# A change to a kernel

A Trainium2 kernel in Tile. Each change is traced through the code before it is run; then its result is given, and at the end why.

## The kernel

This version passes the check below. Parts that the changes do not touch are left out, as marked.

~~~python
import math
from contextlib import ExitStack
import numpy as np
import concourse.bass as bass
import concourse.tile as tile
from concourse import mybir
from concourse._compat import with_exitstack
from concourse.masks import make_identity
F32 = mybir.dt.float32
BF16 = mybir.dt.bfloat16
I32 = mybir.dt.int32
AF = mybir.ActivationFunctionType
ALU = mybir.AluOpType
AX = mybir.AxisListType
PSUM = bass.MemoryType.PSUM
ENG = mybir.EngineType
P = 128
T = 256
PLANS = (2, 6)
def _blocks(B, L):
    return 2 ** int(math.log2(B * L // T) + 1)
def _slots(B, L, NE):
    whole = 2 * B * L // T - _planned(PLANS[1] - 1, L, NE)
    order = []
    for i in range(whole):
        order.append((2, i))
        if i < NE - 1:
            order.append((1, i))
    return order
def _planned(b, L, NE):
    return (2 * (b + 1) * L - NE * (T - 1) + T - 1) // T
def _consts(B, L, NE):
    p = np.arange(P)[:, None]
    block = 1 + np.arange(NE) * _blocks(B, L)
    slots = _slots(B, L, NE)
    slot = np.zeros((P, 3))
    for i, (size, k) in enumerate(slots):
        slot[i] = (2 * k, 0, 1) if size == 2 else (0, k, 0)
    rows = {
        "tri": (p < np.arange(P)[None, :]),
        "region": T * block[None, :] + 0 * p,
# ... lines 42 to 71 left out
):
    nc = tc.nc
    B, L, D = x.shape
    E = owT.shape[0]
    NE = wr.shape[1]
    F = (we.shape[2] * P) // (2 * P + 1)
    NFC = F // P
    NT = L // P
    NEC = E // P
    BW = 2 * L - P
    EPS = 1e-5
    N = B * L
    J = T // P
    BLOCKS = _blocks(B, L)
    SH = int(math.log2(T))
    PAY = D + 1
    const = ctx.enter_context(tc.tile_pool(name="const", bufs=1))
    io = ctx.enter_context(tc.tile_pool(name="io", bufs=3))
    work = ctx.enter_context(tc.tile_pool(name="work", bufs=2))
    small = ctx.enter_context(tc.tile_pool(name="small", bufs=3))
    dram = ctx.enter_context(
        tc.tile_pool(name="dram", bufs=1, space=bass.MemoryType.DRAM)
    )
    ps = ctx.enter_context(tc.tile_pool(name="ps", bufs=4, space=PSUM))
    ps_h = ctx.enter_context(tc.tile_pool(name="ps_h", bufs=2, space=PSUM))
    ps_f = ctx.enter_context(tc.tile_pool(name="ps_f", bufs=2, space=PSUM))
    runs = [[], [(None, None)]]
    def pool(ins, group=None):
        if group is None or group != runs[1][-1][0]:
            runs[0], runs[1] = runs[1], []
        for _, other in runs[0]:
            if other is None:
                continue
            tc.add_manual_dep(
                ins.ins,
                other.name,
                mybir.DependencyInfo(
                    mybir.DependencyClass.NoSync, mybir.DependencyReason.DATA
                ),
                reason="order",
            )
        runs[1].append((group, ins.ins))
        return ins
    def ordered(ins, after):
        for other in after:
            tc.add_manual_dep(
                ins,
                other.name,
                mybir.DependencyInfo(
                    mybir.DependencyClass.Sync, mybir.DependencyReason.DATA
                ),
                reason="all of the rows",
            )
    side = []
    def drip(n):
        while n > 0 and side:
            if next(side[0], side) is side:
                side.pop(0)
            else:
                n -= 1
    def drip_all():
        drip(1 << 30)
    grouped = {"rows": [], "ys": []}
    def apart(ins, group, after=(), beside=()):
        if grouped[group]:
            tc.declare_no_dep(
                ins, group=group, keep=[*after, *beside], reason="other rows"
            )
        tc.add_to_no_dep_group(group, ins)
        grouped[group].append(ins)
        ordered(ins, after)
    x1_all = const.tile([P, B * NT, D], F32, name="x1_all")
    def load_x(b):
        t = x1_all[:, b * NT : (b + 1) * NT, :]
        nc.sync.dma_start(t, x[b].rearrange("(c p) d -> p c d", p=P))
        return t
    nc.scalar.preload_act_table(AF.Silu)
    xs = [load_x(0)]
    uv_sb = const.tile([D, uvT.shape[1]], F32, name="uv_sb")
    nc.sync.dma_start(uv_sb, uvT)
    g_sb = const.tile([P, 1], F32, name="g_sb")
    nc.sync.dma_start(g_sb, g.to_broadcast([P, 1]))
    xs.append(load_x(1))
    gb_sb = const.tile([P, 8], F32, name="gb_sb")
    nc.sync.dma_start(gb_sb, gbcols)
    cos_sb = work.tile([P, L], F32, tag="sc", name="cos_sb")
    nc.sync.dma_start(cos_sb, cosT)
    sin_sb = work.tile([P, L], F32, tag="sc", name="sin_sb")
    nc.sync.dma_start(sin_sb, sinT)
    bias_sb = const.tile([P, BW], F32, name="bias_sb")
    nc.sync.dma_start(bias_sb, rel)
    rs_sb = const.tile([P, D], F32, name="rs_sb")
    nc.sync.dma_start(rs_sb, res_scale.to_broadcast([P, D]))
    for b in range(2, B):
        xs.append(load_x(b))
    rb1 = const.tile([P, NE, NFC], F32, name="rb1")
    nc.sync.dma_start(rb1, b1T)
    ow_sb = const.tile([P, NEC, D], F32, name="ow_sb")
    nc.sync.dma_start(ow_sb, owT.rearrange("(c p) d -> p c d", p=P))
    fgb_sb = const.tile([P, 2], F32, name="fgb_sb")
    nc.sync.dma_start(fgb_sb, fgb)
    wr_sb = const.tile([D, NE], F32, name="wr_sb")
    nc.sync.dma_start(wr_sb, wr)
    br_sb = const.tile([P, NE], F32, name="br_sb")
    nc.sync.dma_start(br_sb, br.to_broadcast([P, NE]))
    cst_sb = const.tile([P, cst.shape[1]], F32, name="cst_sb")
    nc.sync.dma_start(cst_sb, cst)
    ids_sb = const.tile([P, N // P, 2], I32, name="ids_sb")
    nc.sync.dma_start(ids_sb, ids)
    b2_sb = const.tile([NE, D], F32, name="b2_sb")
    nc.sync.dma_start(b2_sb, b2)
    def cc(name):
        at, n = consts[name]
        return cst_sb[:, at : at + n]
    ident = const.tile([P, P], F32, name="ident")
    make_identity(nc, ident)
    ones = const.tile([P, P], F32, name="ones")
    nc.vector.memset(ones, 1.0)
    ones_bf = const.tile([P, P], BF16, name="ones_bf")
    nc.vector.memset(ones_bf, 1.0)
    seen0 = const.tile([P, NE], BF16, name="seen0")
    nc.vector.memset(seen0, 0.0)
    mhalf = const.tile([P, 2 * B * NT], F32, name="mhalf")
    nc.vector.memset(mhalf, -0.5)
    WE_BUFS = 7
    no_rows = const.tile([P, NT, PAY], F32, name="no_rows")
    pool(nc.gpsimd.memset(no_rows, 0.0))
    pool(nc.gpsimd.memset(no_rows[:, :, D:].bitcast(I32), 2 * N))
    rows = dram.tile([T + NE * BLOCKS * T, PAY], F32, name="rows")
    by_expert = rows[T:, :].rearrange("(e r) d -> e r d", e=NE)
    ys = dram.tile([2 * N, D], F32, name="ys")
    lg_all = const.tile([P, B * NT, NE], F32, name="lg_all")
    mv_all = const.tile([P, B * NT, 2], F32, name="mv_all")
    top_all = const.tile([P, 2, B * NT], F32, name="top_all")
    gc = const.tile([P, 2, L], F32, name="gc")
    gs = const.tile([P, 2, L], F32, name="gs")
    gb = const.tile([P, 2, L], F32, name="gb")
    def rope_tables(j):
        nc.vector.tensor_scalar(gc[:, j], cos_sb, gb_sb[:, j : j + 1], None, ALU.mult)
        nc.vector.tensor_scalar(
            gs[:, j], sin_sb, gb_sb[:, 2 + j : 3 + j], None, ALU.mult
        )
        nc.vector.tensor_scalar(
            gb[:, j], cos_sb, gb_sb[:, 4 + j : 5 + j], None, ALU.mult
        )
        nc.vector.scalar_tensor_tensor(
            gb[:, j], sin_sb, gb_sb[:, 6 + j : 7 + j], gb[:, j], ALU.mult, ALU.add
        )
    def moments(mv, src, name):
        st = small.tile([P, NT, 6], F32, tag="st", name=f"st_{name}")
        for c in range(NT):
            nc.vector.bn_stats(st[:, c, :], src[:, c, :])
            drip(1)
        for c in range(NT):
            nc.vector.bn_aggr(mv[:, c, :], st[:, c, :])
    norms = {}
    mv_a = const.tile([P, B * NT, 2], F32, name="mv_a")
    def attention_norms(batches):
        at, n = batches[0] * NT, len(batches) * NT
        mean, var = mv_a[:, at : at + n, 0], mv_a[:, at : at + n, 1]
        name = f"n{batches[0]}"
        sc = const.tile([P, 2, n], F32, name=f"sc_{name}")
# ... lines 234 to 239 left out
        of = const.tile([P, 2, n], F32, name=f"of_{name}")
# ... lines 241 to 247 left out
    def scaled(dst, src, scale, offset):
        for c in range(NT):
            nc.scalar.activation(
                dst[:, c],
                src(c),
                AF.Identity,
                bias=offset[:, c : c + 1],
                scale=scale[:, c : c + 1],
            )
    A = [dict() for _ in range(B)]
    def normed(b):
        sc, of = norms[b]
        xn = work.tile([P, NT, D], F32, tag="xn", name=f"xn_{b}")
        scaled(xn, lambda c: xs[b][:, c, :], sc[:, 1], of[:, 1])
        A[b]["xn"] = xn
    def lined(b):
        sc, of = norms[b]
        xl = work.tile([P, NT, D], F32, tag="xl", name=f"xl_{b}")
        scaled(xl, lambda c: xs[b][:, c, :], sc[:, 0], of[:, 0])
        A[b]["xl"] = xl
    def residual(b):
        xr = work.tile([P, NT, D], F32, tag="xr", name=f"xr_{b}")
        pool(
            nc.gpsimd.tensor_tensor(
                xr,
                A[b]["xl"],
                rs_sb.unsqueeze(1).to_broadcast([P, NT, D]),
                ALU.mult,
            )
        )
        pool(nc.gpsimd.tensor_tensor(xr, xr, xs[b], ALU.add))
        A[b]["xr"] = xr
    def transposed(src, name, home=ps, tag="ps"):
        pt = home.tile([P, L], F32, tag=tag, name=f"pt_{name}")
        for c in range(NT):
            nc.tensor.transpose(pt[:, c * P : (c + 1) * P], src(c), ident)
        return pt
    def turned(b):
        pt = transposed(lambda c: A[b]["xn"][:, c, :], f"a{b}")
        xnT = work.tile([P, L], F32, tag="xnT", name=f"xnT_{b}")
        nc.scalar.copy(xnT, pt)
        A[b]["xnT"] = xnT
    def projected(b, col, name):
        pp = ps.tile([P, L], F32, tag="ps", name=name)
        nc.tensor.matmul(
            pp, uv_sb[:, col : col + P], A[b]["xnT"], start=True, stop=True
        )
        return pp
    def base(b):
        pb = projected(b, 2 * E, f"pb_{b}")
        bT = work.tile([P, L], F32, tag="bT", name=f"bT_{b}")
        nc.scalar.activation(bT, pb, AF.Silu)
        bsT = work.tile([P, L], F32, tag="bsT", name=f"bsT_{b}")
        h = P // 2
        nc.scalar.activation(bsT[:h], pb[h:], AF.Silu)
        nc.scalar.activation(bsT[h:], pb[:h], AF.Silu)
        A[b].update(bT=bT, bsT=bsT)
    def values(b):
        v = work.tile([P, NT, E], F32, tag="v", name=f"v_{b}")
        for h in range(NT // 2):
            pv = ps.tile([P, 2, E], F32, tag="ps", name=f"pv_{b}_{h}")
            for c in range(2):
                at = (2 * h + c) * P
                nc.tensor.matmul(
                    pv[:, c, :],
                    A[b]["xnT"][:, at : at + P],
                    uv_sb[:, E : 2 * E],
                    start=True,
                    stop=True,
                )
            nc.scalar.activation(v[:, 2 * h : 2 * h + 2, :], pv, AF.Silu)
        A[b]["v"] = v
    def gates(b):
        u = work.tile([P, NEC, L], F32, tag="u", name=f"u_{b}")
        for c in range(NEC):
            pu = projected(b, c * P, f"pu_{b}_{c}")
            nc.scalar.activation(u[:, c, :], pu, AF.Silu)
        A[b]["u"] = u
    def roped(b):
        def both(t):
            return t.unsqueeze(1).to_broadcast([P, 2, L])
        t = work.tile([P, 2, L], F32, tag="rope_t", name=f"rope_t_{b}", bufs=1)
        r = work.tile([P, 2, L], F32, tag="rope", name=f"rope_{b}")
        for o, x0, x1, op in (
            (r, both(A[b]["bT"]), gc, ALU.mult),
            (t, both(A[b]["bsT"]), gs, ALU.mult),
            (r, r, t, ALU.add),
            (r, r, gb, ALU.add),
        ):
            nc.vector.tensor_tensor(o, x0, x1, op)
            drip(2)
        A[b].update(q=r[:, 0], k=r[:, 1])
    def scores(b):
        q, k = A[b]["q"], A[b]["k"]
        kern = work.tile([P, NT, L], F32, tag="kern", name=f"kern_{b}")
        for jt in range(NT):
            psc = ps.tile([P, L], F32, tag="ps", name=f"psc_{b}_{jt}")
            nc.tensor.matmul(
                psc, k[:, jt * P : (jt + 1) * P], q, start=True, stop=True
            )
            t = work.tile([P, L], F32, tag="sc", name=f"sc_{b}_{jt}")
            if jt < 2:
                at = L - P - jt * P
                nc.vector.tensor_tensor(t, psc, bias_sb[:, at : at + L], ALU.add)
                drip(1)
                nc.vector.scalar_tensor_tensor(
                    kern[:, jt, :], t, 0.0, t, ALU.max, ALU.mult
                )
                drip(1)
            else:
                nc.scalar.activation(t, psc, AF.Relu, bias=bias_sb[:, 0:1])
                nc.scalar.activation(kern[:, jt, :], t, AF.Square)
        A[b]["kern"] = kern
    def mixed(b, c):
        v, kern = A[b]["v"], A[b]["kern"]
        if c == 0:
            A[b]["ua"] = work.tile([P, NEC, L], F32, tag="ua", name=f"ua_{b}")
        pav = ps.tile([P, L], F32, tag="ps", name=f"pav_{b}_{c}")
        for jt in range(NT):
            nc.tensor.matmul(
                pav,
                v[:, jt, c * P : (c + 1) * P],
                kern[:, jt, :],
                start=(jt == 0),
                stop=(jt == NT - 1),
            )
        A[b][f"pav{c}"] = pav
    def gated(b, c):
        nc.vector.scalar_tensor_tensor(
            A[b]["ua"][:, c, :],
            A[b][f"pav{c}"],
            1.0 / P,
            A[b]["u"][:, c, :],
            ALU.mult,
            ALU.mult,
        )
    def merged(b):
        po = ps_h.tile([P, NT, D], F32, tag="ph", name=f"pout_{b}")
        for it in range(NT):
            for c in range(NEC):
                nc.tensor.matmul(
                    po[:, it, :],
                    A[b]["ua"][:, c, it * P : (it + 1) * P],
                    ow_sb[:, c, :],
                    start=(c == 0),
                    stop=(c == NEC - 1),
                )
        x1 = x1_all[:, b * NT : (b + 1) * NT, :]
        nc.vector.tensor_tensor(x1, po, A[b]["xr"], ALU.add)
        A[b]["x1"] = x1
    def over_experts(t):
        return t.unsqueeze(2).to_broadcast([P, NT, NE])
    def over_tokens(t):
        return t.unsqueeze(1).to_broadcast([P, NT, NE])
    s_all = const.tile([P, B, 2, NT], F32, name="s_all")
    o_all = const.tile([P, B, 2, NT], F32, name="o_all")
    def route_moments(b):
        mv = mv_all[:, b * NT : (b + 1) * NT, :]
        moments(mv, A[b]["x1"], f"r{b}")
        s, o = s_all[:, b], o_all[:, b]
        nc.vector.tensor_scalar(
            s[:, 0], mv[:, :, 1], 1.0 + EPS, EPS * EPS, ALU.mult, ALU.add
        )
        nc.vector.tensor_scalar(s[:, 1], mv[:, :, 1], EPS, None, ALU.add)
        flat = s.rearrange("p k n -> p (k n)")
        pool(nc.gpsimd.tensor_tensor(flat, flat, mhalf[:, : 2 * NT], ALU.pow))
        A[b].update(s=s, o=o, mean=mv[:, :, 0])
    def payload_scales(b):
        s, o = A[b]["s"], A[b]["o"]
        nc.vector.scalar_tensor_tensor(
            o[:, 0], A[b]["mean"], -1.0, s[:, 0], ALU.mult, ALU.mult
        )
    def payload(b):
        s, o = A[b]["s"][:, 0], A[b]["o"][:, 0]
        pay = work.tile([P, NT, 2, PAY], F32, tag="pay", name=f"pay_{b}")
        scaled(
            pay[:, :, :, :D],
            lambda c: A[b]["x1"][:, c, :].unsqueeze(1).to_broadcast([P, 2, D]),
            s,
            o,
        )
        nc.vector.tensor_copy(
            pay[:, :, :, D].bitcast(I32), ids_sb[:, b * NT : (b + 1) * NT, :]
        )
        A[b]["pay"] = pay
    def route_turned(b):
        pt = transposed(lambda c: A[b]["pay"][:, c, 0, :D], f"f{b}", ps_f, "pf")
        xT = work.tile([P, L], F32, tag="xnT", name=f"fxT_{b}")
        nc.scalar.activation(
            xT, pt, AF.Identity, bias=fgb_sb[:, 1:2], scale=fgb_sb[:, 0:1]
        )
        A[b]["fxT"] = xT
    def logits(b):
        pl = ps_f.tile([P, NT, NE], F32, tag="pf", name=f"pl_{b}")
        for c in range(NT):
            nc.tensor.matmul(
                pl[:, c, :],
                A[b]["fxT"][:, c * P : (c + 1) * P],
                wr_sb,
                start=True,
                stop=True,
            )
        A[b]["pl"] = pl
    seen = [seen0]
    def choose(b):
# ... lines 453 to 455 left out
        one = small.tile([P, 2, NT, NE], F32, tag="one", name=f"one_{b}")
        def first_max(t, k):
            m = top_all[:, k, b * NT : (b + 1) * NT]
            nc.vector.tensor_reduce(m, t, AX.X, ALU.max)
            yield
            o = one[:, k]
# ... lines 462 to 465 left out
            at = small.tile([P, NT], F32, tag=f"top{k}", name=f"top{k}_{b}")
# ... lines 467 to 471 left out
        rest = small.tile([P, NT, NE], F32, tag="rest", name=f"rest_{b}")
# ... lines 473 to 475 left out
        mask = small.tile([P, NT, NE], BF16, tag="mask", name=f"mask_{b}")
        nc.vector.tensor_tensor(mask, one[:, 0], one[:, 1], ALU.add)
        A[b].update(one=one, mask=mask)
        yield
    def ranked(b):
        while "mask" not in A[b]:
            drip(1)
        mask = A[b]["mask"]
        A[b]["seen"] = seen[-1]
        pr = ps_f.tile([P, NT, NE], F32, tag="pf", name=f"pr_{b}")
        nc.tensor.matmul(pr, tri_bf, mask, start=True, stop=False)
        for c in range(1, NT):
            nc.tensor.matmul(
                pr[:, c:, :], ones_bf, mask[:, : NT - c, :], start=False, stop=False
            )
        nc.tensor.matmul(
            pr, ones_bf, over_tokens(A[b]["seen"]), start=False, stop=True
        )
        A[b]["pr"] = pr
    def placed(b):
        place = small.tile([P, NT, NE], F32, tag="place", name=f"place_{b}")
        nc.vector.tensor_tensor(place, A[b]["pr"], over_tokens(cc("region")), ALU.add)
        one = A[b]["one"]
        nc.vector.tensor_tensor(
            one, one, place.unsqueeze(1).to_broadcast([P, 2, NT, NE]), ALU.mult
        )
        at = small.tile([P, 2 * NT], I32, tag="at", name=f"at_{b}")
        with nc.allow_low_precision("whole numbers under 2^24"):
            nc.vector.tensor_reduce(
                at, one.rearrange("p k c e -> p (k c) e"), AX.X, ALU.add
            )
        A[b]["at"] = at
    def count(b):
        n = small.tile([P, NE], F32, tag="n", name=f"n_{b}")
        nc.vector.tensor_reduce(
            n, A[b]["mask"].rearrange("p c e -> p e c"), AX.X, ALU.add
        )
        s = small.tile([P, NE], BF16, tag="seen", name=f"seen_{b}", bufs=4)
        nc.vector.tensor_tensor(s, n, A[b]["seen"], ALU.add)
        seen.append(s)
    def dispatch(b, chunks=range(NT)):
        at, pay = A[b]["at"], A[b]["pay"]
        for c in chunks:
            for k in range(2):
                i = pool(
                    nc.gpsimd.indirect_dma_start(
                        out=rows[:, :],
                        out_offset=bass.IndirectOffsetOnAxis(
                            ap=at[:, k * NT + c : k * NT + c + 1], axis=0
                        ),
                        in_=pay[:, c, k, :],
                        in_offset=None,
                    ),
                    "rows",
                ).ins
                apart(i, "rows", fills[: b + 2])
    ext = const.tile([P, 4, NE], F32, name="ext")
    nc.vector.memset(ext[:, 0], 0.0)
    old = const.tile([P, 2, NE], F32, name="old")
    def counted(b):
        pn = ps_f.tile([P, NE], F32, tag="pf", name=f"pn_{b}")
        nc.tensor.matmul(pn, ones_bf, seen[b + 1], start=True, stop=True)
        n = small.tile([P, NE], F32, tag="pn", name=f"count_{b}")
        nc.vector.tensor_copy(n, pn)
        A[b]["pn"] = n
    def blocks(b, dst, more):
        ni = small.tile([P, NE], I32, tag="ni", name=f"n_int_{b}_{more}")
        nc.vector.tensor_scalar(ni, A[b]["pn"], float(more), None, ALU.add)
        yield
        nc.vector.tensor_scalar(ni, ni, SH, None, ALU.arith_shift_right)
        yield
        nc.vector.tensor_scalar(dst, ni, 2.0, None, ALU.mult)
        yield
    def over(t, n):
        return t.unsqueeze(1).to_broadcast([P, n, NE])
    def ends(name, n, last):
        taken = ext[:, 0]
        if n > 1:
            part = ext[:, 1:n]
            nc.vector.tensor_tensor(part, old[:, : n - 1], over(last, n - 1), ALU.min)
            yield
            nc.vector.tensor_tensor(part, part, over(taken, n - 1), ALU.max)
            yield
    def table(name, n, at, end, halves):
        first = small.tile([P, n], F32, tag="first", name=f"first_{name}")
        nc.vector.tensor_tensor(first, end, halves[0], ALU.subtract)
        yield
        what = small.tile([P, n], F32, tag="what", name=f"what_{name}")
        nc.vector.tensor_tensor(what, halves[1], first, ALU.subtract)
        yield
        mine = small.tile([P, n], F32, tag="mine", name=f"mine_{name}")
# ... lines 567 to 572 left out
        where = const.tile([P, 1], I32, name=f"where_{name}")
# ... lines 574 to 577 left out
    def summed(name, n, halves):
        end = small.tile([P, n], F32, tag="end", name=f"end_{name}")
        nc.vector.tensor_tensor_scan(
            end, cc("ones")[:, :n], halves, 0.0, ALU.mult, ALU.add
        )
        yield
        return end
    def plan(b, K):
        n = min(max(b - 2, 1), 3)
        yield from blocks(b, ext[:, n], 0)
        yield from ends(b, n, ext[:, n])
        taken = ext[:, 0]
        halves = small.tile([P, n, NE], F32, tag="halves", name=f"halves_{b}")
        nc.vector.tensor_tensor(halves, ext[:, 1 : n + 1], ext[:, :n], ALU.subtract)
        yield
        at = small.tile([P, n, NE], F32, tag="from", name=f"from_{b}")
        nc.vector.tensor_tensor(at, ext[:, :n], over(cc("half"), n), ALU.add)
        yield
        flat = [t.rearrange("p k e -> p (k e)") for t in (halves, at)]
        end = yield from summed(b, n * NE, flat[0])
        where, first = yield from table(b, n * NE, cc("step"), end, flat)
        nc.vector.tensor_scalar(first, first, -1.0, 2.0 * K, ALU.mult, ALU.add)
        yield
        nc.vector.tensor_scalar(first, first, 0.0, None, ALU.max)
        yield
        nc.vector.tensor_tensor(first, first, flat[0], ALU.min)
        yield
        for k in range(n):
            nc.vector.tensor_tensor(
                taken, taken, first[:, k * NE : (k + 1) * NE], ALU.add
            )
            yield
        return where
    def touched(b):
        yield from blocks(b, old[:, b - 3], T - 1)
    def last_plan(z):
        n = 5 * NE
        halves = const.tile([P, 5, NE], F32, name="halves_last")
        at = const.tile([P, 5, NE], F32, name="from_last")
        ni = small.tile([P, NE], I32, tag="ni", name="n_int_last")
# ... lines 618 to 621 left out
        single = small.tile([P, NE], F32, tag="single", name="single")
# ... lines 623 to 651 left out
        slot = cc("slot")
        t = small.tile([P, 3], F32, tag="slot", name="slot_last")
        all_, own, v = (t[:, i : i + 1] for i in range(3))
# ... lines 655 to 673 left out
        where, _ = yield from table("last", n, v, end, flat)
        return where
    fills = []
    def fill(lo, hi):
# ... lines 678 to 684 left out
        for b in range(lo, hi):
            i = nc.sync.dma_start(
# ... lines 687 to 690 left out
                .unsqueeze(1)
                .to_broadcast([P, NE, NT * PAY]),
            ).ins
            new.append(i)
        for i in new:
            tc.add_to_no_dep_group("rows", i)
            grouped["rows"].append(i)
            fills.append(i)
    acc = const.tile([P, NFC, D], F32, name="c_parts")
    c_total = const.tile([P, D], F32, name="c_total")
    W = {}
    def own_load(e):
        w = io.tile([P, we.shape[2]], F32, tag="we", name=f"wo_{e}", bufs=WE_BUFS)
        nc.sync.dma_start(w, we[e])
        W[e] = w
    def own_part(e):
        z = acc
        if e > 0:
            z = work.tile([P, NFC, D], F32, tag="z", name=f"z_{e}", bufs=1)
        pool(
            nc.gpsimd.tensor_tensor(
                z,
                W.pop(e)[:, F : 2 * F].rearrange("p (c d) -> p c d", d=D),
                rb1[:, e, :].unsqueeze(2).to_broadcast([P, NFC, D]),
                ALU.mult,
            )
        )
        if e > 0:
            pool(nc.gpsimd.tensor_tensor(acc, acc, z, ALU.add))
    def own_terms():
        pt = ps_f.tile([P, D], F32, tag="pf", name="pc_total")
        for c in range(NFC):
            nc.tensor.matmul(pt, ones, acc[:, c], start=(c == 0), stop=False)
        nc.tensor.matmul(pt, ones[:NE], b2_sb, start=False, stop=True)
        nc.vector.tensor_copy(c_total, pt)
    S = {}
    writes = []
    def step_loads(s, plan_of, i, size, after):
        half = nc.sync.value_load(
            plan_of[i : i + 1, 0:1], min_val=0, max_val=2 * NE * BLOCKS - 2
        )
        e = (half >> int(math.log2(2 * BLOCKS))).with_bounds(min_val=0, max_val=NE - 1)
        w = io.tile([P, we.shape[2]], F32, tag="we", name=f"we_{s}", bufs=WE_BUFS)
        nc.sync.dma_start(w, we[bass.ds(e, 1)].rearrange("o p f -> (o p) f"))
        xs_t = io.tile([P, J, PAY], F32, tag="xs", name=f"xs_{s}", bufs=11)[:, :size]
        load = nc.sync.dma_start(
            xs_t,
            rows[bass.ds(half * P, size * P), :].rearrange("(p j) d -> p j d", j=size),
        )
        apart(load.ins, "rows", after)
        S[s] = dict(xs=xs_t, w=w, size=size)
    def step_turned(s):
        n = S[s]["size"]
        px = ps_f.tile([P, n * P], F32, tag="pf", name=f"px_{s}")
        for j in range(n):
            nc.tensor.transpose(
                px[:, j * P : (j + 1) * P], S[s]["xs"][:, j, :D], ident
            )
        xT = work.tile([P, n * P], F32, tag=f"xT{n}", name=f"xT_{s}")
        nc.scalar.activation(
            xT, px, AF.Identity, bias=fgb_neg[:, 1:2], scale=fgb_neg[:, 0:1]
        )
        b1 = S[s]["w"][:, 2 * F :]
        m = small.tile([P, 2, NFC], F32, tag="m", name=f"m_{s}")
        nc.scalar.activation(m[:, 0], b1, AF.Relu, scale=-1.0)
        nc.scalar.activation(m[:, 1], b1, AF.Relu)
        S[s].update(xT=xT, m=m)
    def step_hidden(s, parts=1):
        w, m, n = S[s]["w"], S[s]["m"], S[s]["size"] * P
        h = work.tile([P, NFC, n], F32, tag=f"h{n}", name=f"h_{s}")
        size = n // parts
        for k in range(parts):
            at = slice(k * size, (k + 1) * size)
            for i in range(NFC // 2):
                home, tag = (ps, "ps") if state["free"] else (ps_h, "ph")
                ph = home.tile([P, 2, size], F32, tag=tag, name=f"ph_{s}_{k}_{i}")
                for c in range(2 * i, 2 * i + 2):
                    nc.tensor.matmul(
                        ph[:, c % 2, :],
                        w[:, c * P : (c + 1) * P],
                        S[s]["xT"][:, at],
                        start=True,
                        stop=True,
                    )
                for c in range(2 * i, 2 * i + 2):
                    nc.vector.scalar_tensor_tensor(
                        h[:, c, at],
                        ph[:, c % 2, :],
                        m[:, 0, c : c + 1],
                        m[:, 1, c : c + 1].to_broadcast([P, size]),
                        ALU.add,
                        ALU.min,
                    )
                    drip(state["rate"])
            S[s]["h"] = h
            yield
    def step_out(s, parts=1):
        w, h, n = S[s]["w"], S[s]["h"], S[s]["size"]
        y = io.tile([P, n, D], F32, tag=f"y{n}", name=f"y_{s}", bufs=7 if n > 1 else 4)
        size = n // parts
        for k in range(parts):
            home, tag = (ps_h, "ph") if state["free"] else (ps_f, "pf")
            py = home.tile([P, size, D], F32, tag=tag, name=f"py_{s}_{k}")
            for j in range(size):
                at = k * size + j
                for c in range(NFC):
                    nc.tensor.matmul(
                        py[:, j, :],
                        h[:, c, at * P : (at + 1) * P],
                        w[:, F + c * P : F + (c + 1) * P],
                        start=(c == 0),
                        stop=(c == NFC - 1),
                    )
            nc.vector.tensor_tensor(
                y[:, k * size : (k + 1) * size],
                c_total.unsqueeze(1).to_broadcast([P, size, D]),
                py,
                ALU.subtract,
            )
            drip(state["rate"])
            S[s]["y"] = y
            step_sent(s, range(k * size, (k + 1) * size))
            yield
    def step_sent(s, blocks):
        if state["hold"]:
            held_back.append((s, blocks))
            return
        y = S[s]["y"]
        for j in blocks:
            i = pool(
                nc.gpsimd.indirect_dma_start(
                    out=ys[:, :],
                    out_offset=bass.IndirectOffsetOnAxis(
                        ap=S[s]["xs"][:, j, D:].bitcast(I32), axis=0
                    ),
                    in_=y[:, j, :],
                    in_offset=None,
                    bounds_check=2 * N - 1,
                    oob_is_err=False,
                ),
                "ys",
            ).ins
            apart(i, "ys")
            writes.append(i)
    sc_all = const.tile([P, 2, B * NT], F32, name="scores")
    def softmax():
        n = B * NT
        p = const.tile([P, n, NE], F32, name="probs")
        m = top_all[:, 0]
        nc.vector.tensor_tensor(
            p, lg_all, m.unsqueeze(2).to_broadcast([P, n, NE]), ALU.subtract
        )
        s = sc_all
        nc.vector.tensor_tensor(s[:, 1], top_all[:, 1], m, ALU.subtract)
        yield
        nc.scalar.activation(p, p, AF.Exp)
        nc.scalar.activation(s[:, 1], s[:, 1], AF.Exp)
        yield
        nc.vector.tensor_reduce(s[:, 0], p, AX.X, ALU.add)
        nc.vector.reciprocal(s[:, 0], s[:, 0])
        nc.vector.tensor_tensor(s[:, 1], s[:, 1], s[:, 0], ALU.mult)
        yield
    def rest_scales():
        nc.vector.scalar_tensor_tensor(
            o_all[:, :, 1],
            mv_all[:, :, 0].rearrange("p (b c) -> p b c", b=B),
            -1.0,
            s_all[:, :, 1],
            ALU.mult,
            ALU.mult,
        )
        nc.vector.tensor_scalar(s_all[:, :, 1], s_all[:, :, 1], 1.0, None, ALU.add)
    def rest_of(b):
        x1 = A[b]["x1"]
        scaled(x1, lambda c: x1[:, c, :], A[b]["s"][:, 1], A[b]["o"][:, 1])
    by_token = ys[:, :].rearrange("(p n k) d -> p n k d", p=P, k=2)
    reads = []
    def combined(b, after):
        tag = ("v", "u", "ua", "pay")[b % 4]
        y = work.tile([P, NT, 2, D], F32, tag=tag, name=f"Y_{b}")
        i = nc.sync.dma_start(y, by_token[:, b * NT : (b + 1) * NT]).ins
        apart(i, "ys", after, reads)
        reads.append(i)
        A[b]["Y"] = y
    def finished(b):
        y, x1 = A[b]["Y"], A[b]["x1"]
        for c in range(NT):
            at = b * NT + c
            nc.scalar.activation(
                y[:, c, 1, :], y[:, c, 1, :], AF.Copy, scale=sc_all[:, 1, at : at + 1]
            )
            nc.vector.scalar_tensor_tensor(
                x1[:, c, :],
                y[:, c, 0, :],
                sc_all[:, 0, at : at + 1],
                x1[:, c, :],
                ALU.mult,
                ALU.add,
            )
        nc.vector.tensor_tensor(x1, x1, y[:, :, 1, :], ALU.add)
    def stored(b):
        nc.sync.dma_start(out[b].rearrange("(c p) d -> p c d", p=P), A[b]["x1"])
    state = dict(s=0, loaded=0, turned=0, rate=1, free=False, hold=False)
    todo = []
    def more_steps(which, sizes, after):
        for i, size in enumerate(sizes):
            todo.append((which, i, size, after))
    AHEAD = 5
    def load_steps(upto):
        while state["loaded"] < min(upto, len(todo)):
            s = state["loaded"]
            step_loads(s, *todo[s])
            state["loaded"] += 1
    def turn_step(s):
        if s == state["turned"] and s < len(todo):
            step_turned(s)
            state["turned"] += 1
    held_back = []
    def unit(mid=None, hold=False, rate=1):
        s = state["s"]
        state.update(rate=rate, hold=hold)
        load_steps(s + 1 + AHEAD)
        if s < len(todo):
            turn_step(s)
            for _ in step_hidden(s):
                pass
        turn_step(s + 1)
        if mid:
            mid()
        if s > 0:
            for _ in step_out(s - 1):
                pass
        state["s"] += 1
    def last_unit():
        s = NSTEPS - 1
        for _ in zip(step_hidden(s, 2), step_out(s - 1, 2)):
            pass
        for _ in step_out(s, 2):
            pass
    def send_held():
        state["hold"] = False
        for s, blocks in held_back:
            step_sent(s, blocks)
        held_back.clear()
    plans = {
        b: _planned(b, L, NE) - (_planned(b - 1, L, NE) if b > PLANS[0] else 0)
        for b in range(*PLANS)
    }
    slots = _slots(B, L, NE)
    n_first = sum(plans.values())
    NSTEPS = n_first + len(slots)
    def held(blocks):
        return n_first + blocks + NE - 1
    old_done = {3: held(NE + 1), 4: held(5 * 2 * L // T + NE - n_first)}
    with tc.manual_schedule(engines={ENG.PE, ENG.Activation, ENG.DVE, ENG.SP}):
        tri_bf = const.tile([P, P], BF16, name="tri_bf")
        fgb_neg = const.tile([P, 2], F32, name="fgb_neg")
        def norm(b):
            moments(mv_a[:, b * NT : (b + 1) * NT, :], xs[b], f"a{b}")
        norm(0)
        first = attention_norms([0])
# ... lines 952 to 958 left out
        norms_of = {}
        for group in ([2, 3], [4, 5], [6, 7]):
            norms_of[group[0]] = attention_norms(group)
        rope_tables(0)
        rope_tables(1)
# ... lines 964 to 971 left out
        def chosen(b):
            side.insert(0, choose(b))
            drip(1)
        def route_end(b):
            placed(b)
            count(b)
            dispatch(b)
        def made_plan(b):
            counted(b)
            def chain():
                if b in (3, 4):
                    yield from touched(b)
                after = list(grouped["rows"])
                if b in plans:
                    where = yield from plan(b, plans[b])
                    more_steps(where, [2] * plans[b], after)
                if b == B - 1:
                    where = yield from last_plan(b)
                    more_steps(where, [size for size, _ in slots], after)
            side.append(chain())
        for i in range(B):
            if i != 1:
                turned(i)
            if i > 5:
                turn_step(state["s"])
            if i == 0:
                normed(1)
# ... lines 999 to 1011 left out
            if i > 1:
                payload(i - 2)
            if i - 3 in plans:
                made_plan(i - 3)
            if i != 1:
                roped(i)
            if i > 6:
                unit()
            if i > 0:
                mixed(i - 1, 1)
# ... lines 1022 to 1077 left out
        made_plan(a - 1)
        state["free"] = True
        def last_merged():
            merged(z)
            route_moments(z)
            logits(a)
            side.insert(0, choose_and_scale())
            drip(1)
        def choose_and_scale():
            for n, _ in enumerate(choose(a)):
                if n == 6:
                    payload_scales(z)
                yield
        def last_payload():
            payload(z)
        def routed(b):
            ranked(b)
            route_end(b)
        def last_logits():
            logits(z)
            chosen(z)
        def last_routed():
            routed(z)
            send_held()
        unit(last_merged, rate=0)
        unit(last_payload, rate=3)
        unit(lambda: routed(a), hold=True)
        route_turned(z)
        unit(last_logits, hold=True)
        unit(rate=3, hold=True)
        unit(last_routed, rate=2)
        drip_all()
        unit(lambda: made_plan(z), rate=4)
        unit(rate=4)
        unit(rate=4)
        drip_all()
        while state["s"] < n_first:
            unit()
        rest_scales()
        probs = softmax()
        b, k, ready = 0, 0, {}
        while state["s"] < NSTEPS - 1:
            unit()
            s = state["s"]
            for i in old_done:
                if s == old_done[i] + 1:
                    ready[i] = list(writes)
            next(probs, None)
            if b < B and s > 21:
                rest_of(b)
                b += 1
            if s == old_done[3] + 2:
                for i in range(4):
                    combined(i, ready[3])
            if s == old_done[4] + 2:
                combined(4, ready[4])
            if s == old_done[3] + 4:
                finished(k)
                k += 1
        last_unit()
        for i in range(5, B):
            combined(i, writes)
        for i in range(k):
            stored(i)
        for i in range(k, B):
            finished(i)
            stored(i)
def _rope_tables(L, S):
    half = S // 2
    inv_freq = (10000.0 ** (np.arange(half) / half)).astype(np.float32)
    angle = np.arange(L, dtype=np.float32)[None, :] * inv_freq[:, None]
    cos = np.cos(angle.astype(np.float64)).astype(np.float32)
    sin = np.sin(angle.astype(np.float64)).astype(np.float32)
    return np.concatenate([cos, cos]), np.concatenate([-sin, sin])
def kernel(
    L0_attn_x,
# ... lines 1154 to 1168 left out
):
    import concourse.bacc as bacc
    from concourse.bass_utils import run_bass_kernel_spmd
    B, L, D = L0_attn_x.shape
    S = L0_attn_gamma.shape[1]
    NE, F = L0_ffn_b1.shape
    swap = np.r_[S // 2 : S, 0 : S // 2]
    gamma, beta = np.asarray(L0_attn_gamma).T, np.asarray(L0_attn_beta).T
    at = np.arange(P)[:, None] - np.arange(2 * L - P)[None, :] + 2 * L - 1 - P
    at = np.minimum(at, L0_attn_w_rel.shape[0] - 1)
# ... lines 1179 to 1207 left out
    args = [
        nc.dram_tensor(n, a.shape, mybir.dt.from_np(a.dtype), kind="ExternalInput").ap()
        for n, a in arrays.items()
    ]
    args.append(nc.dram_tensor("out_x", (B, L, D), F32, kind="ExternalOutput").ap())
# ... lines 1213 to 1217 left out
~~~

## The check

Each version is built for the chip and then run in the instruction-level simulator with its race detector on. The run must end, and the outputs must be finite and agree with the reference within bounds. A version can fail by a data race, a semaphore race, a deadlock, NaN or inf, wrong values, a read of memory that it has not written, or a refusal by the build. The simulator fills memory that was never written with NaN and refuses most reads of bytes that still belong to an earlier tile. Tile gives a tile its slot at its first write; tiles of one tag take their slots in the order in which the code first writes them, while other ready work may be reordered; a deadlock over slots is found when the kernel is built.

## Change 1, to the kernel above

~~~diff
--- before.py
+++ after.py
@@ -1,5 +1,6 @@
 import math
 from contextlib import ExitStack
+from functools import partial
 import numpy as np
 import concourse.bass as bass
 import concourse.tile as tile
@@ -131,6 +132,18 @@
                 n -= 1
     def drip_all():
         drip(1 << 30)
+    waiting = {"rows": [], "ys": []}
+    def scatter(group):
+        i = waiting[group].pop(0)()
+        return i
+    def pace(ins):
+        for group in ("rows", "ys"):
+            if waiting[group]:
+                ordered(scatter(group), [ins.ins])
+                return
+    def scatter_all(group, leave=0):
+        while len(waiting[group]) > leave:
+            scatter(group)
     grouped = {"rows": [], "ys": []}
     def apart(ins, group, after=(), beside=()):
         if grouped[group]:
@@ -334,7 +347,9 @@
             (r, r, t, ALU.add),
             (r, r, gb, ALU.add),
         ):
-            nc.vector.tensor_tensor(o, x0, x1, op)
+            ins = nc.vector.tensor_tensor(o, x0, x1, op)
+            if o is r:
+                pace(ins)
             drip(2)
         A[b].update(q=r[:, 0], k=r[:, 1])
     def scores(b):
@@ -350,8 +365,10 @@
                 at = L - P - jt * P
                 nc.vector.tensor_tensor(t, psc, bias_sb[:, at : at + L], ALU.add)
                 drip(1)
-                nc.vector.scalar_tensor_tensor(
-                    kern[:, jt, :], t, 0.0, t, ALU.max, ALU.mult
+                pace(
+                    nc.vector.scalar_tensor_tensor(
+                        kern[:, jt, :], t, 0.0, t, ALU.max, ALU.mult
+                    )
                 )
                 drip(1)
             else:
@@ -373,7 +390,7 @@
             )
         A[b][f"pav{c}"] = pav
     def gated(b, c):
-        nc.vector.scalar_tensor_tensor(
+        ins = nc.vector.scalar_tensor_tensor(
             A[b]["ua"][:, c, :],
             A[b][f"pav{c}"],
             1.0 / P,
@@ -381,6 +398,7 @@
             ALU.mult,
             ALU.mult,
         )
+        pace(ins)
     def merged(b):
         po = ps_h.tile([P, NT, D], F32, tag="ph", name=f"pout_{b}")
         for it in range(NT):
@@ -393,7 +411,7 @@
                     stop=(c == NEC - 1),
                 )
         x1 = x1_all[:, b * NT : (b + 1) * NT, :]
-        nc.vector.tensor_tensor(x1, po, A[b]["xr"], ALU.add)
+        pace(nc.vector.tensor_tensor(x1, po, A[b]["xr"], ALU.add))
         A[b]["x1"] = x1
     def over_experts(t):
         return t.unsqueeze(2).to_broadcast([P, NT, NE])
@@ -418,6 +436,7 @@
             o[:, 0], A[b]["mean"], -1.0, s[:, 0], ALU.mult, ALU.mult
         )
     def payload(b):
+        rows_written(b - 2)
         s, o = A[b]["s"][:, 0], A[b]["o"][:, 0]
         pay = work.tile([P, NT, 2, PAY], F32, tag="pay", name=f"pay_{b}")
         scaled(
@@ -513,22 +532,33 @@
         s = small.tile([P, NE], BF16, tag="seen", name=f"seen_{b}", bufs=4)
         nc.vector.tensor_tensor(s, n, A[b]["seen"], ALU.add)
         seen.append(s)
-    def dispatch(b, chunks=range(NT)):
+    row_writes = []
+    def rows_written(b):
+        n = max(2 * NT * (b + 1), 0)
+        while len(row_writes) < n:
+            scatter("rows")
+        return row_writes[:n]
+    def dispatch(b):
         at, pay = A[b]["at"], A[b]["pay"]
-        for c in chunks:
+        def one(c, k):
+            i = pool(
+                nc.gpsimd.indirect_dma_start(
+                    out=rows[:, :],
+                    out_offset=bass.IndirectOffsetOnAxis(
+                        ap=at[:, k * NT + c : k * NT + c + 1], axis=0
+                    ),
+                    in_=pay[:, c, k, :],
+                    in_offset=None,
+                ),
+                "rows",
+            ).ins
+            apart(i, "rows", fills[: b + 2])
+            row_writes.append(i)
+            return i
+        scatter_all("rows")
+        for c in range(NT):
             for k in range(2):
-                i = pool(
-                    nc.gpsimd.indirect_dma_start(
-                        out=rows[:, :],
-                        out_offset=bass.IndirectOffsetOnAxis(
-                            ap=at[:, k * NT + c : k * NT + c + 1], axis=0
-                        ),
-                        in_=pay[:, c, k, :],
-                        in_offset=None,
-                    ),
-                    "rows",
-                ).ins
-                apart(i, "rows", fills[: b + 2])
+                waiting["rows"].append(partial(one, c, k))
     ext = const.tile([P, 4, NE], F32, name="ext")
     nc.vector.memset(ext[:, 0], 0.0)
     old = const.tile([P, 2, NE], F32, name="old")
@@ -725,19 +755,20 @@
         nc.vector.tensor_copy(c_total, pt)
     S = {}
     writes = []
-    def step_loads(s, plan_of, i, size, after):
+    def step_loads(s, plan_of, i, size, b):
+        row_writes = rows_written(b)
         half = nc.sync.value_load(
             plan_of[i : i + 1, 0:1], min_val=0, max_val=2 * NE * BLOCKS - 2
         )
         e = (half >> int(math.log2(2 * BLOCKS))).with_bounds(min_val=0, max_val=NE - 1)
         w = io.tile([P, we.shape[2]], F32, tag="we", name=f"we_{s}", bufs=WE_BUFS)
         nc.sync.dma_start(w, we[bass.ds(e, 1)].rearrange("o p f -> (o p) f"))
-        xs_t = io.tile([P, J, PAY], F32, tag="xs", name=f"xs_{s}", bufs=11)[:, :size]
+        xs_t = io.tile([P, J, PAY], F32, tag="xs", name=f"xs_{s}", bufs=8)[:, :size]
         load = nc.sync.dma_start(
             xs_t,
             rows[bass.ds(half * P, size * P), :].rearrange("(p j) d -> p j d", j=size),
         )
-        apart(load.ins, "rows", after)
+        apart(load.ins, "rows", fills + row_writes)
         S[s] = dict(xs=xs_t, w=w, size=size)
     def step_turned(s):
         n = S[s]["size"]
@@ -750,6 +781,9 @@
         nc.scalar.activation(
             xT, px, AF.Identity, bias=fgb_neg[:, 1:2], scale=fgb_neg[:, 0:1]
         )
+        at = small.tile([P, J], I32, tag="own", name=f"own_{s}", bufs=12)
+        nc.scalar.copy(at[:, :n], S[s]["xs"][:, :, D].bitcast(I32))
+        S[s]["at"] = at
         b1 = S[s]["w"][:, 2 * F :]
         m = small.tile([P, 2, NFC], F32, tag="m", name=f"m_{s}")
         nc.scalar.activation(m[:, 0], b1, AF.Relu, scale=-1.0)
@@ -773,7 +807,7 @@
                         stop=True,
                     )
                 for c in range(2 * i, 2 * i + 2):
-                    nc.vector.scalar_tensor_tensor(
+                    ins = nc.vector.scalar_tensor_tensor(
                         h[:, c, at],
                         ph[:, c % 2, :],
                         m[:, 0, c : c + 1],
@@ -782,11 +816,13 @@
                         ALU.min,
                     )
                     drip(state["rate"])
+                pace(ins)
             S[s]["h"] = h
             yield
     def step_out(s, parts=1):
         w, h, n = S[s]["w"], S[s]["h"], S[s]["size"]
-        y = io.tile([P, n, D], F32, tag=f"y{n}", name=f"y_{s}", bufs=7 if n > 1 else 4)
+        scatter_all("ys", 12 if s < n_first else 6)
+        y = io.tile([P, n, D], F32, tag=f"y{n}", name=f"y_{s}", bufs=9 if n > 1 else 5)
         size = n // parts
         for k in range(parts):
             home, tag = (ps_h, "ph") if state["free"] else (ps_f, "pf")
@@ -801,27 +837,25 @@
                         start=(c == 0),
                         stop=(c == NFC - 1),
                     )
-            nc.vector.tensor_tensor(
+            ins = nc.vector.tensor_tensor(
                 y[:, k * size : (k + 1) * size],
                 c_total.unsqueeze(1).to_broadcast([P, size, D]),
                 py,
                 ALU.subtract,
             )
-            drip(state["rate"])
             S[s]["y"] = y
             step_sent(s, range(k * size, (k + 1) * size))
+            pace(ins)
+            drip(state["rate"])
             yield
     def step_sent(s, blocks):
-        if state["hold"]:
-            held_back.append((s, blocks))
-            return
-        y = S[s]["y"]
-        for j in blocks:
+        y, at = S[s]["y"], S[s]["at"]
+        def one(j):
             i = pool(
                 nc.gpsimd.indirect_dma_start(
                     out=ys[:, :],
                     out_offset=bass.IndirectOffsetOnAxis(
-                        ap=S[s]["xs"][:, j, D:].bitcast(I32), axis=0
+                        ap=at[:, j : j + 1], axis=0
                     ),
                     in_=y[:, j, :],
                     in_offset=None,
@@ -832,6 +866,14 @@
             ).ins
             apart(i, "ys")
             writes.append(i)
+            return i
+        for j in blocks:
+            waiting["ys"].append(partial(one, j))
+    def written(s):
+        n = sum(todo[i][2] for i in range(s))
+        while len(writes) < n:
+            scatter("ys")
+        return writes[:n]
     sc_all = const.tile([P, 2, B * NT], F32, name="scores")
     def softmax():
         n = B * NT
@@ -890,11 +932,11 @@
         nc.vector.tensor_tensor(x1, x1, y[:, :, 1, :], ALU.add)
     def stored(b):
         nc.sync.dma_start(out[b].rearrange("(c p) d -> p c d", p=P), A[b]["x1"])
-    state = dict(s=0, loaded=0, turned=0, rate=1, free=False, hold=False)
+    state = dict(s=0, loaded=0, turned=0, rate=1, free=False)
     todo = []
-    def more_steps(which, sizes, after):
+    def more_steps(which, sizes, b):
         for i, size in enumerate(sizes):
-            todo.append((which, i, size, after))
+            todo.append((which, i, size, b))
     AHEAD = 5
     def load_steps(upto):
         while state["loaded"] < min(upto, len(todo)):
@@ -905,10 +947,9 @@
         if s == state["turned"] and s < len(todo):
             step_turned(s)
             state["turned"] += 1
-    held_back = []
-    def unit(mid=None, hold=False, rate=1):
+    def unit(mid=None, rate=1):
         s = state["s"]
-        state.update(rate=rate, hold=hold)
+        state["rate"] = rate
         load_steps(s + 1 + AHEAD)
         if s < len(todo):
             turn_step(s)
@@ -926,12 +967,7 @@
         for _ in zip(step_hidden(s, 2), step_out(s - 1, 2)):
             pass
         for _ in step_out(s, 2):
-            pass
-    def send_held():
-        state["hold"] = False
-        for s, blocks in held_back:
-            step_sent(s, blocks)
-        held_back.clear()
+            scatter_all("ys")
     plans = {
         b: _planned(b, L, NE) - (_planned(b - 1, L, NE) if b > PLANS[0] else 0)
         for b in range(*PLANS)
@@ -981,13 +1017,12 @@
             def chain():
                 if b in (3, 4):
                     yield from touched(b)
-                after = list(grouped["rows"])
                 if b in plans:
                     where = yield from plan(b, plans[b])
-                    more_steps(where, [2] * plans[b], after)
+                    more_steps(where, [2] * plans[b], b)
                 if b == B - 1:
                     where = yield from last_plan(b)
-                    more_steps(where, [size for size, _ in slots], after)
+                    more_steps(where, [size for size, _ in slots], b)
             side.append(chain())
         for i in range(B):
             if i != 1:
@@ -1098,13 +1133,12 @@
             chosen(z)
         def last_routed():
             routed(z)
-            send_held()
         unit(last_merged, rate=0)
         unit(last_payload, rate=3)
-        unit(lambda: routed(a), hold=True)
+        unit(lambda: routed(a))
         route_turned(z)
-        unit(last_logits, hold=True)
-        unit(rate=3, hold=True)
+        unit(last_logits)
+        unit(rate=3)
         unit(last_routed, rate=2)
         drip_all()
         unit(lambda: made_plan(z), rate=4)
@@ -1115,28 +1149,25 @@
             unit()
         rest_scales()
         probs = softmax()
-        b, k, ready = 0, 0, {}
+        b, k = 0, 0
         while state["s"] < NSTEPS - 1:
             unit()
             s = state["s"]
-            for i in old_done:
-                if s == old_done[i] + 1:
-                    ready[i] = list(writes)
             next(probs, None)
             if b < B and s > 21:
                 rest_of(b)
                 b += 1
             if s == old_done[3] + 2:
                 for i in range(4):
-                    combined(i, ready[3])
+                    combined(i, written(old_done[3]))
             if s == old_done[4] + 2:
-                combined(4, ready[4])
+                combined(4, written(old_done[4]))
             if s == old_done[3] + 4:
                 finished(k)
                 k += 1
         last_unit()
         for i in range(5, B):
-            combined(i, writes)
+            combined(i, written(NSTEPS))
         for i in range(k):
             stored(i)
         for i in range(k, B):
~~~

### Trace

1. The hunks in order, without judgement.
- Import of `partial`; queues `waiting["rows"]` and `waiting["ys"]`; `scatter`, `pace`, `scatter_all`.
- `roped`, `scores`, `gated`, `merged`: `pace(...)` on the DVE instruction.
- `payload(b)`: begins with `rows_written(b - 2)`; tag `pay`, two slots.
- `dispatch`: queues 8 closures in place of issuing them; reads `at` (three slots) and `pay`; adds list `row_writes`.
- `step_loads`: takes `b`; tag `xs` goes from 11 to 8 slots; waits on `fills + row_writes`.
- `step_turned`: new tile `own`, 12 slots, I32 `[P, 2]`, written by a ScalarE copy.
- `step_hidden`: `pace(ins)`.
- `step_out`: `scatter_all("ys", 12 or 6)`; `y2` 7 to 9 slots, `y1` 4 to 5; `drip` moves later.
- `step_sent`: closures; offsets come from `own`. `written(s)` is new.
- `hold`, `held_back`, `send_held` and `ready` go; `last_unit` drains; callers changed.

2. Names and return values. `pace(ins)` uses `ins.ins`, as `pool` does. `scatter` returns the closure's `i`, which is already `.ins`, and `ordered(i, [ins.ins])` takes the same kinds as before. `payload` stands above `rows_written` in the text, but is called only after both exist. In `step_loads` the local `row_writes` hides the outer list only there, and `rows_written` appends through its own closure. `one` binds `b`, `at`, `pay` of its own `dispatch` call, and `partial` fixes `c, k`. No late binding remains.

3. Can a wait form a cycle? A delayed scatter waits on a DVE instruction traced before it. `pool` links it only to earlier Pool instructions. Pool is not among the manual engines, so scatters of one run may swap, but none of them waits on a later one. Every new edge points backwards; only slot reuse could point forward, which steps 4 to 7 test.

4. Slots of `pay` and `at`. pay_2 reuses pay_0. `payload(2)` calls `rows_written(0)`, so n = 2*4*1 = 8 and all of batch 0's scatters are traced before the write. For b = 0 and 1, n = max(-8, 0) and max(0, 0), both 0. For b = 7, n = 48, batches 0 to 5. Would `scatter("rows")` pop an empty list? That needs `dispatch(b-2)` not yet called; the earlier code issued those reads in `dispatch` and reused the same two slots, and printed `made_plan(i - 3)` needs `seen[i-2]`, so `count(i-3)` precedes it within iteration i, and its predecessor's dispatch follows with `route_end`. For `at`, `dispatch(b)` first runs `scatter_all("rows")`, so at_{b-1} has all readers long before at_{b+2} is written.

5. Slots of `y`. With planned steps, all size 2, `step_out(s)` leaves at most 12 scatters, hence 6 tiles, s-6 to s-1. y_s takes the slot of y_{s-9}, already fully read in trace order. From n_first on, at most 6 remain. In the alternating stretch 2,1,2,1 these are 4 steps, with 2 of size 1, against 5 slots of `y1`. At s = n_first the cut is to 6 immediately. In the last unit, `step_out(s-1, 2)` allocates once per call and the queue is cut at its start. The count fits.

6. Slots of `own`. Unit s runs `turn_step(s + 1)` before `step_out(s - 1)`. The queue then holds at most 12 + 2 = 14 scatters, steps s-8 to s-2. own_{s+1} replaces own_{s-11}. Later, 6 + 2 = 8 scatters span about six steps. Twelve slots leave room.

7. Slots of `xs`. Unit s loads up to index s+5, which replaces xs_{s-3}. Its readers are now the transposes and the new copy in `step_turned(s-3)`, traced in unit s-4 or s-3. For s = 3, xs_8 replaces xs_0, turned earlier. Scatters no longer read `xs`, so 8 slots suffice; the unchanged `we` with 7 slots is tighter.

8. The new copy. `at[:, :n]` is `[P, n]` and `xs[:, :, D].bitcast(I32)` is `[P, n]` too, the bitcast form `payload` already uses. Both lie in SBUF, which ScalarE reads and writes. Does arithmetic spoil the ids? The Trainium skill, on ScalarE, gives fp32 internal compute; the ids stay at or below 2N = 8192 if B = 8 and L = 512 (NT = 4), exact in fp32. A padding id 2N survives and is still dropped by `bounds_check=2 * N - 1`. Column D of each loaded row comes from a fill or a scatter, and the load is ordered after both. The DMA reads `own` through an ordinary tracked tile, columns 0 to n-1 only, all written.

9. Row loads. Old waits were `grouped["rows"]` at chain start. New waits are all `fills` plus the first 8*(b+1) row writes. For b = 2 that is 24 scatters, batches 0 to 2; for b = 7 all 64. FIFO popping keeps `row_writes` in batch order, since `dispatch` empties the queue before adding. The old list also held earlier loads, which only read. `load_steps` runs after `made_plan(b)`, itself after `dispatch(b)`, so the pops have material. The rows scatter keeps `fills[: b + 2]`. Lines of `fill` are partly left out, yet its group entries are unchanged.

10. Reads of `ys`. The old `ready[3]` was taken when s == old_done[3]+1, when `step_out(old_done[3]-1)` had been traced. `written(old_done[3])` sums `todo[i][2]`, the size, for i from 0 to old_done[3]-1: the same steps. `writes` grows in FIFO step order, so the prefix is right. Scatters traced after the read belong to other tokens, as the same step boundary guarantees. For batch 4 likewise. At the end, `scatter_all("ys")` runs after each yield of `step_out(s, 2)`, including the last, and `written(NSTEPS)` covers everything.

11. The removed hold. It only moved scatters later. Ungated scatters now use `pool(..., "rows")` or `"ys"`, and each change of group adds NoSync edges to the previous run, so the two groups keep a fixed Pool order. Data waits are those of steps 9 and 10. Moving `drip` behind `step_sent` changes DVE order between independent tiles; the side generators do not touch `y`.

12. Space, padded to 32 bytes: `y2` adds 2*1024, `y1` adds 512, `own` adds 12*32 = 384, and `xs` gives back 3*1056 = 3168. The net is -224 bytes, so this part shrinks. PSUM tags are untouched.

13. Y_3 and Y_7 reuse `pay`. By unit old_done[3]+1 loads with b = 7 have forced `rows_written(7)`, so no queued row scatter still needs pay_6 or pay_7.

14. Weighing: no fault was met. The riskiest new access is the late scatter's read of `y` and `own`, closed by `scatter_all("ys", 12 if s < n_first else 6)` against 9, 5 and 12 slots; for DRAM, `written(...)` and `rows_written(b)` supply the waits. What remains is the hidden middle of the batch loop. The forecast is a pass.

Verdict before the run: it passes the check (chance of passing: 84 in 100).

### Result

The version passed the check.

## Why change 1 passed

A near version deadlocked:

~~~text
DeadlockException: Deadlock detected!
Tile pay_7_2159 (needed by I-2160, InstActivation from kernel.py::263) is waiting for a slot of tag 'pay' of pool 'work' (bufs=2); all of that tag's slots are held by pay_5_1644, pay_6_1985.
If the tiles on a line above must be live at the same time, raise bufs= for their tag or give some of them another tag.
  line 1240, in kernel: with tile.TileContext(nc) as tc:
~~~

From that version to this one:

~~~diff
--- before.py
+++ after.py
@@ -437,4 +437,5 @@
         )
     def payload(b):
+        rows_written(b - 2)
         s, o = A[b]["s"][:, 0], A[b]["o"][:, 0]
         pay = work.tile([P, NT, 2, PAY], F32, tag="pay", name=f"pay_{b}")
@@ -533,4 +534,9 @@
         seen.append(s)
     row_writes = []
+    def rows_written(b):
+        n = max(2 * NT * (b + 1), 0)
+        while len(row_writes) < n:
+            scatter("rows")
+        return row_writes[:n]
     def dispatch(b):
         at, pay = A[b]["at"], A[b]["pay"]
@@ -751,7 +757,5 @@
     writes = []
     def step_loads(s, plan_of, i, size, b):
-        n = 2 * NT * (b + 1)
-        while len(row_writes) < n:
-            scatter("rows")
+        row_writes = rows_written(b)
         half = nc.sync.value_load(
             plan_of[i : i + 1, 0:1], min_val=0, max_val=2 * NE * BLOCKS - 2
@@ -765,5 +769,5 @@
             rows[bass.ds(half * P, size * P), :].rearrange("(p j) d -> p j d", j=size),
         )
-        apart(load.ins, "rows", fills + row_writes[:n])
+        apart(load.ins, "rows", fills + row_writes)
         S[s] = dict(xs=xs_t, w=w, size=size)
     def step_turned(s):
~~~

The place most likely to break is the two-slot tag `pay`. `dispatch` no longer issues the scatters that read `pay[:, c, k, :]`; it queues them, and `pace` or a later drain traces them. `payload(7)` is called by `last_payload`, in the unit before `routed(a)`, whose `dispatch(6)` holds the next `scatter_all("rows")`. Scatters of batch 5 can therefore still be queued when pay_7 is first written.

In the near version they evidently were. Its message shows pay_7 needed by an activation while "all of that tag's slots are held by pay_5_1644, pay_6_1985". A scatter that `pace` traces later is tied by `ordered(scatter(group), [ins.ins])` to a DVE instruction that, in the manually ordered engines, likely comes behind work needing pay_7. The slot then never frees. The message names the tiles, not that last edge.

Here `rows_written(b - 2)` runs before the tile's first write. For b = 7 it forces 2 * NT * 6 scatters, 48 with NT = 4, which covers batches 0 to 5, so every reader of pay_5 is already traced. The rule, from the stated Tile behaviour and the message, is that a slot's old readers must not depend on work behind its next first write. The tag's `bufs=2` is unchanged; before the change, `dispatch` issued the reads at once. No chip run is shown.

The trace in hindsight. Step 4 decided it: it found `payload` forcing "n = 48, batches 0 to 5", after step 3 had said only slot reuse could point forward. Step 14 ranked the reads of `y` and `own` as riskiest, while the near run broke on `pay`.

Step 6 is false at "8 scatters span about six steps": with sizes alternating 2 and 1, a queue cut to 6 spans four steps, and the next step makes five. Twelve slots still cover it.

Step 11 is false where it says that moving `drip` behind `step_sent` changes the DVE order. `step_sent` and `pace` trace no DVE instruction, so the subtraction and then the dripped work follow each other on DVE as before; what moves is the place of the Pool scatters in the trace.

Step 4's point that the queue is never popped empty rested partly on the left-out batch loop; the pass settles that for this build, and also the slot counts and waits of steps 5 to 10 as far as the build and the simulator check them. Step 8's 8192 rests on an L that is not printed.

To carry over. When a change queues a tile's reads to be traced later, check for each rotating tag that the reads of the tile being replaced are traced before the new tile's first write, especially in the tail where the usual drain comes later.
